# Attention unit epilogue: evacuation of the PSUM row sums shared between ScalarE and VectorE, with new semaphore counts and a simpler score order on TensorE

A Trainium2 kernel in raw Bass, reviewed for correctness before it was run.

## The reference

~~~python
import numpy as np
import jax
import jax.numpy as jnp
def _softmax(x, axis=-1):
    return jax.nn.softmax(x, axis=axis)
def _gelu(x):
    return jax.nn.gelu(x, approximate=True)
def _silu(x):
    return jax.nn.silu(x)
def _sigmoid(x):
    return jax.nn.sigmoid(x)
def _layernorm(x, axis=-1, eps=1e-05):
    m = jnp.mean(x, axis=axis, keepdims=True)
    v = jnp.var(x, axis=axis, keepdims=True)
    return (x - m) / jnp.sqrt(v + eps)
def _scatter_add(tgt, idx, src, axis=0):
    return tgt.at[idx].add(src)
def _segment_sum(src, seg, n):
    return jax.ops.segment_sum(src, seg, n)
kernel_name = 'mk_macaron_d1_jaxref_r4_947964'
def setup_inputs(seed: int=0):
    np.random.seed(seed)
    _w = jnp.asarray
    def _L0_attn_setup():
        import jax, jax.numpy as jnp
        import numpy as np
        B, S, E, H = (2, 512, 256, 16)
        HD = E // H
        def _rope_tables(seq_len, head_dim, dtype=jnp.float32):
            i = jnp.arange(head_dim // 2, dtype=dtype)
            angles = jnp.power(jnp.asarray(10000.0, dtype), 2.0 * i / head_dim)
            theta = jnp.arange(seq_len, dtype=dtype)[:, None] * angles[None, :]
            cos = jnp.cos(theta)[None, :, None, :]
            sin = jnp.sin(theta)[None, :, None, :]
            return (cos, sin)
        def _apply_rope(t, cos, sin):
            tr, ti = (t[..., 0::2], t[..., 1::2])
            out_r = tr * cos - ti * sin
            out_i = tr * sin + ti * cos
            return jnp.stack([out_r, out_i], axis=-1).reshape(t.shape)
        key = jax.random.key(seed)
        ks = jax.random.split(key, 5)
        x = jax.random.normal(ks[0], (B, S, E), dtype=jnp.float32)
        w_q = jax.random.normal(ks[1], (H * HD, E), dtype=jnp.float32) * 0.02
        w_k = jax.random.normal(ks[2], (H * HD, E), dtype=jnp.float32) * 0.02
        w_v = jax.random.normal(ks[3], (H * HD, E), dtype=jnp.float32) * 0.02
        w_o = jax.random.normal(ks[4], (E, H * HD), dtype=jnp.float32) * 0.02
        return {'x': x, 'w_q': w_q, 'w_k': w_k, 'w_v': w_v, 'w_o': w_o}
    _L0_attn_in = _L0_attn_setup()
    def _L0_ffn_setup():
        import jax, jax.numpy as jnp
        import numpy as np
        BLOCK = 16
        _GRID = jnp.array([0.0, 0.5, 1.0, 1.5, 2.0, 3.0, 4.0, 6.0], dtype=jnp.float32)
        _MID = jnp.array([0.25, 0.75, 1.25, 1.75, 2.5, 3.5, 5.0], dtype=jnp.float32)
        def fp4_quant_dequant(x):
            shape = x.shape
            xb = x.reshape(shape[:-1] + (shape[-1] // BLOCK, BLOCK))
            scale = jnp.max(jnp.abs(xb), axis=-1, keepdims=True) / 6.0
            scale = jnp.maximum(scale, jnp.float32(1e-12))
            xn = xb / scale
            idx = jnp.searchsorted(_MID, jnp.abs(xn))
            q = _GRID[idx] * jnp.sign(xn) * scale
            return q.reshape(shape)
        def fp4_linear(x, w):
            xq = fp4_quant_dequant(x)
            wq = fp4_quant_dequant(w)
            return jnp.einsum('bsk,nk->bsn', xq, wq)
        key = jax.random.key(seed)
        k1, k2, k3, k4 = jax.random.split(key, 4)
        H, I = (256, 704)
        x = jax.random.normal(k1, (4, 1024, H), dtype=jnp.float32)
        w_gate = jax.random.normal(k2, (I, H), dtype=jnp.float32) * 0.02
        w_up = jax.random.normal(k3, (I, H), dtype=jnp.float32) * 0.02
        w_down = jax.random.normal(k4, (H, I), dtype=jnp.float32) * 0.02
        return {'x': x, 'w_gate': w_gate, 'w_up': w_up, 'w_down': w_down}
    _L0_ffn_in = _L0_ffn_setup()
    _d = {'L0_attn_x': _L0_attn_in['x'], 'L0_attn_w_q': _L0_attn_in['w_q'], 'L0_attn_w_k': _L0_attn_in['w_k'], 'L0_attn_w_v': _L0_attn_in['w_v'], 'L0_attn_w_o': _L0_attn_in['w_o'], 'L0_ffn_w_gate': _L0_ffn_in['w_gate'], 'L0_ffn_w_up': _L0_ffn_in['w_up'], 'L0_ffn_w_down': _L0_ffn_in['w_down']}
    _x0 = _d['L0_attn_x']
    _d['L0_attn_x'] = jax.random.normal(jax.random.fold_in(jax.random.key(seed), 1), (1, 4096, 256), dtype=_x0.dtype)
    del _x0
    return _d
def reference(L0_attn_x, L0_attn_w_q, L0_attn_w_k, L0_attn_w_v, L0_attn_w_o, L0_ffn_w_gate, L0_ffn_w_up, L0_ffn_w_down):
    def _L0_attn_ref(x, w_q, w_k, w_v, w_o):
        import jax, jax.numpy as jnp
        import numpy as np
        B, S, E, H = (2, 512, 256, 16)
        HD = E // H
        def _rope_tables(seq_len, head_dim, dtype=jnp.float32):
            i = jnp.arange(head_dim // 2, dtype=dtype)
            angles = jnp.power(jnp.asarray(10000.0, dtype), 2.0 * i / head_dim)
            theta = jnp.arange(seq_len, dtype=dtype)[:, None] * angles[None, :]
            cos = jnp.cos(theta)[None, :, None, :]
            sin = jnp.sin(theta)[None, :, None, :]
            return (cos, sin)
        def _apply_rope(t, cos, sin):
            tr, ti = (t[..., 0::2], t[..., 1::2])
            out_r = tr * cos - ti * sin
            out_i = tr * sin + ti * cos
            return jnp.stack([out_r, out_i], axis=-1).reshape(t.shape)
        b, s, _ = x.shape
        q = (x @ w_q.T).reshape(b, s, H, HD)
        k = (x @ w_k.T).reshape(b, s, H, HD)
        v = (x @ w_v.T).reshape(b, s, H, HD)
        cos, sin = _rope_tables(s, HD, x.dtype)
        q = _apply_rope(q, cos, sin)
        k = _apply_rope(k, cos, sin)
        att = jnp.einsum('bqhd,bkhd->bhqk', q, k) / jnp.sqrt(jnp.asarray(HD, x.dtype))
        att = jax.nn.softmax(att, axis=-1)
        y = jnp.einsum('bhqk,bkhd->bqhd', att, v).reshape(b, s, H * HD)
        return y @ w_o.T
    def _L0_ffn_ref(x, w_gate, w_up, w_down):
        import jax, jax.numpy as jnp
        import numpy as np
        BLOCK = 16
        _GRID = jnp.array([0.0, 0.5, 1.0, 1.5, 2.0, 3.0, 4.0, 6.0], dtype=jnp.float32)
        _MID = jnp.array([0.25, 0.75, 1.25, 1.75, 2.5, 3.5, 5.0], dtype=jnp.float32)
        def fp4_quant_dequant(x):
            shape = x.shape
            xb = x.reshape(shape[:-1] + (shape[-1] // BLOCK, BLOCK))
            scale = jnp.max(jnp.abs(xb), axis=-1, keepdims=True) / 6.0
            scale = jnp.maximum(scale, jnp.float32(1e-12))
            xn = xb / scale
            idx = jnp.searchsorted(_MID, jnp.abs(xn))
            q = _GRID[idx] * jnp.sign(xn) * scale
            return q.reshape(shape)
        def fp4_linear(x, w):
            xq = fp4_quant_dequant(x)
            wq = fp4_quant_dequant(w)
            return jnp.einsum('bsk,nk->bsn', xq, wq)
        gate = fp4_linear(x, w_gate)
        y = fp4_linear(x, w_up)
        h = jax.nn.silu(gate) * y
        return fp4_linear(h, w_down)
    x = L0_attn_x
    x = x + 0.5 * _L0_ffn_ref(_layernorm(x, axis=-1), L0_ffn_w_gate, L0_ffn_w_up, L0_ffn_w_down)
    x = x + _L0_attn_ref(_layernorm(x, axis=-1), L0_attn_w_q, L0_attn_w_k, L0_attn_w_v, L0_attn_w_o)
    x = x + 0.5 * _L0_ffn_ref(_layernorm(x, axis=-1), L0_ffn_w_gate, L0_ffn_w_up, L0_ffn_w_down)
    return x
_drawn_inputs = setup_inputs
def setup_inputs(seed=0):
    import zlib
    import numpy as np
    out = dict(_drawn_inputs(seed))
    spreads = {}
    factors = {'L0_attn_w_q': 8.0, 'L0_attn_w_k': 8.0, 'L0_attn_w_v': 8.0, 'L0_attn_w_o': 8.0}
    for name, (base, spread) in spreads.items():
        noise = np.random.default_rng([zlib.crc32(name.encode()), seed]).standard_normal(out[name].shape)
        drawn = base * np.exp(spread * noise) if base else spread * noise
        out[name] = jnp.asarray(drawn.astype(out[name].dtype))
    for name, factor in factors.items():
        out[name] = (out[name] * factor).astype(out[name].dtype)
    return out
~~~

## The kernel before

This version passed the check below.

Parts that the change does not touch are left out, as marked.

~~~python
from contextlib import ExitStack
import concourse.bass as bass
from concourse import mybir
F32 = mybir.dt.float32
BF16 = mybir.dt.bfloat16
U32 = mybir.dt.uint32
ALU = mybir.AluOpType
ACT = mybir.ActivationFunctionType
AX = mybir.AxisListType
P = 128
TOK = 4096
E = 256
KE = E // P
NT = TOK // P
HEADS = 16
HD = E // HEADS
INNER = 704
BLOCK = 16
XB = E // BLOCK
HB = INNER // BLOCK
HALF = INNER // 2
WG = 88
NG = INNER // WG
KI = 6
LAST = INNER - 5 * P
EPS = 1e-5
NP = 3
Q_RUNS = [(0, 0, 3), (3, 0, 2), (5, 0, 1)]
K_RUNS = [(0, 0, 1), (1, 0, 1), (2, 0, 1), (3, 1, 1), (4, 1, 1), (5, 2, 1)]
ROWS = HD * 6
SHIFT = 2
QB = 512
NQB = TOK // QB
QT = QB // P
KT = TOK // P
UNITS = HEADS * NQB
VW = 32
EXPONENT = 0x7F800000
MAGIC = 1.5 * 2.0 ** 22
NUDGE = 1.0 - 2.0 ** -22
def wait(engine, sem, value):
    if not isinstance(value, int) or value > 0:
        engine.wait_ge(sem, value)
def blocks(ap):
    return ap.rearrange("p (b k) -> p b k", k=BLOCK)
class Quant:
    STEPS = 7
# ... lines 48 to 52 left out
def quantise(v, *quants):
    for k in range(Quant.STEPS + 1):
        for q in quants:
# ... lines 56 to 70 left out
            elif k == 6:
                ins = v.tensor_tensor(q.t, q.t, q.e, ALU.add)
            else:
                ins = v.tensor_tensor(q.codes, q.t, q.e, ALU.subtract)
            ins.then_inc(q.step if k < Quant.STEPS else q.done, 1)
class Layout:
    pass
def memory(nc, ctx):
    m = Layout()
    def sb(name, shape, dt=F32):
        return ctx.enter_context(nc.sbuf_tensor(name, shape, dt))
# ... lines 82 to 85 left out
    m.v = sb("v", [P, KT, HEADS, HD])
    m.y = sb("y", [P, UNITS, QT, HD])
    m.stats = sb("stats", [P, NT, 6])
    m.mean = sb("mean", [P, NT, 2])
    m.rstd = sb("rstd", [P, NT])
    return m
def prepare(nc, m, w_gate, w_up, w_down, x_in, ident_in):
    with ExitStack() as ctx:
        def sb(name, shape, dt=F32):
            return ctx.enter_context(nc.sbuf_tensor(name, shape, dt))
# ... lines 96 to 105 left out
        ps = ctx.enter_context(nc.psum_tensor("wp_ps", [P, 4, 4 * P], F32))
        s_load = [ctx.enter_context(nc.semaphore(f"wp_load{i}")) for i in range(4)]
        s_x = ctx.enter_context(nc.semaphore("wp_x"))
        s_step = ctx.enter_context(nc.semaphore("wp_step"))
        s_code = ctx.enter_context(nc.semaphore("wp_code"))
        s_quant = ctx.enter_context(nc.semaphore("wp_quant"))
        s_turn = ctx.enter_context(nc.semaphore("wp_turn"))
        s_copy = ctx.enter_context(nc.semaphore("wp_copy"))
# ... lines 114 to 123 left out
        for c in range(KI):
            n = P if c < KI - 1 else LAST
            for o in range(KE):
                turns.append((2, wd[:, o, c * P:c * P + n], P, n, m.w_dn[0:n, c, o * P:(o + 1) * P]))
# ... lines 128 to 163 left out
        def _(a):
            for n, (_, _, rows, cols, dst) in enumerate(turns):
                a.wait_ge(s_turn, n + 1)
                a.copy(dst, ps[0:cols, n % 4, 0:rows]).then_inc(s_copy, 1)
def layernorm_stats(nc, m, name):
    with ExitStack() as ctx:
        root = ctx.enter_context(nc.sbuf_tensor(name + "_root", [P, NT], F32))
        s_step = ctx.enter_context(nc.semaphore(name + "_step"))
        s_var = ctx.enter_context(nc.semaphore(name + "_var"))
        s_root = ctx.enter_context(nc.semaphore(name + "_root"))
# ... lines 174 to 186 left out
def ffn(nc, m, name, out=None):
    with ExitStack() as ctx:
        def sb(n, shape, dt=F32):
            return ctx.enter_context(nc.sbuf_tensor(f"{name}_{n}", shape, dt))
        def sem(n):
            return ctx.enter_context(nc.semaphore(f"{name}_{n}"))
# ... lines 193 to 203 left out
        ps_x = ctx.enter_context(nc.psum_tensor(name + "_ps_x", [P, 512], F32))
        ps_gu = ctx.enter_context(nc.psum_tensor(name + "_ps_gu", [P, 4, 512], F32))
        ps_h = ctx.enter_context(nc.psum_tensor(name + "_ps_h", [P, 2, 512], F32))
        ps_d = ctx.enter_context(nc.psum_tensor(name + "_ps_d", [P, 512], F32))
        s_x_step, s_h_step, s_xn = sem("x_step"), sem("h_step"), sem("xn")
        s_x_codes, s_x_quant, s_x_turn, s_x_copy = (sem("x_" + n) for n in ("codes", "quant", "turn", "copy"))
        s_gate, s_up, s_silu, s_h = sem("gate"), sem("up"), sem("silu"), sem("h")
        s_h_codes, s_h_quant, s_h_turn, s_h_copy = (sem("h_" + n) for n in ("codes", "quant", "turn", "copy"))
        s_down, s_added, s_out = sem("down"), sem("added"), sem("out")
        block = ctx.enter_context(nc.Block())
        gate = ps_gu[:, 0:2, 0:HALF]
        up = ps_gu[:, 2:4, 0:HALF]
        @block.vector
        def _(v):
# ... lines 218 to 257 left out
            for i in range(NT - 3, NT):
                hidden(i)
                if i == NT - 3:
                    quantise(v, h_codes(i), x_codes(i + 2))
                else:
                    quantise(v, h_codes(i))
                add(i - 2)
# ... lines 265 to 289 left out
        def _(pe):
# ... lines 291 to 310 left out
            def turn_h(i):
                pe.wait_ge(s_h_quant, i + 1)
                wait(pe, s_h_copy, i)
                for c in range(KI):
                    n = P if c < KI - 1 else LAST
                    mm = pe.transpose(ps_h[0:n, c // 4, (c % 4) * P:(c % 4 + 1) * P],
                                      h_q[:, c * P:c * P + n], m.ident[:])
                mm.then_inc(s_h_turn, 1)
            def down(i):
                pe.wait_ge(s_h_copy, i + 1)
                wait(pe, s_added, i)
                for c in range(KI):
                    n = P if c < KI - 1 else LAST
                    mm = pe.matmul(ps_d[:, 0:E], h_turned[0:n, c, :], m.w_dn[0:n, c, :],
                                   start=(c == 0), stop=(c == KI - 1))
# ... lines 326 to 345 left out
        def _(a):
            def copy_x(i):
                a.wait_ge(s_x_turn, i + 1)
                wait(a, s_up, i)
                a.copy(x_turned[:].rearrange("p k q -> p (k q)"), ps_x[:, 0:E]).then_inc(s_x_copy, 1)
            def silu_gate(i):
                a.wait_ge(s_gate, i + 1)
                wait(a, s_h, i)
                a.activation(silu[:].rearrange("p (a b) -> p a b", a=2), gate, ACT.Silu).then_inc(s_silu, 1)
            def copy_h(i):
                a.wait_ge(s_h_turn, i + 1)
                wait(a, s_down, i)
                a.copy(h_turned[:, 0:4, :].rearrange("p k q -> p (k q)"), ps_h[:, 0, :])
                a.copy(h_turned[:, 4, :], ps_h[:, 1, 0:P])
                a.copy(h_turned[0:LAST, 5, :], ps_h[0:LAST, 1, P:2 * P]).then_inc(s_h_copy, 1)
            copy_x(0)
            for i in range(2):
# ... lines 363 to 371 left out
            copy_h(NT - 1)
        if out is not None:
            @block.sync
            def _(sp):
# ... lines 376 to 379 left out
def project(nc, m, wqkv, cos_in, sin_in, q_parts, k_parts):
    with ExitStack() as ctx:
        def sb(n, shape, dt=F32):
            return ctx.enter_context(nc.sbuf_tensor("pj_" + n, shape, dt))
        def sem(n):
            return ctx.enter_context(nc.semaphore("pj_" + n))
        G = E // P
        J = 2 * G
# ... lines 388 to 391 left out
        straight, crossed, rot = (sb(n, [P, 2, 2 * E]) for n in ("straight", "crossed", "rot"))
        rest = sb("rest", [P, J, QB])
        parts = sb("parts", [P, J, NP, QB], BF16)
        ps_x = ctx.enter_context(nc.psum_tensor("pj_ps_x", [P, 512], F32))
        ps_v = ctx.enter_context(nc.psum_tensor("pj_ps_v", [P, 512], F32))
        ps_qk = ctx.enter_context(nc.psum_tensor("pj_ps_qk", [P, 2, 2 * E], F32))
        ps_job = ctx.enter_context(nc.psum_tensor("pj_ps_job", [P, J, QB], F32))
        s_load, s_norm, s_turn, s_copy, s_qkv, s_vcopy = (
            sem(n) for n in ("load", "norm", "turn", "copy", "qkv", "vcopy"))
        s_prod, s_rot, s_rturn, s_p0, s_rest, s_p1, s_p2 = (
            sem(n) for n in ("prod", "rot", "rturn", "p0", "rest", "p1", "p2"))
        s_put = [sem(f"put{j}") for j in range(J)]
        block = ctx.enter_context(nc.Block())
        def heads(ap):
# ... lines 406 to 421 left out
        def _(pe):
# ... lines 423 to 447 left out
            def chunk(c, first=False, last=False):
                for t in range(QT):
                    n = QT * c + t
                    qkv(n, t)
                    if not (last and t == QT - 1):
                        turn_x(n + 1, (t + 1) % QT)
                    if not (first and t == 0):
                        turn_rot(n - 1, (t - 1) % QT, c if t else c - 1)
            pe.wait_ge(s_load, 48)
            turn_x(0, 0)
# ... lines 458 to 463 left out
        def _(v):
# ... lines 465 to 484 left out
            def chunk(c, first=False, last=False):
                for t in range(QT):
                    n = QT * c + t
                    if not (last and t >= QT - 2):
                        normalise(n + 2, (t + 2) % QT)
                    rotate(n, t)
                    if t == 0 and not first:
                        rests(c - 1)
            v.wait_ge(s_load, 48)
# ... lines 494 to 501 left out
        def _(g):
# ... lines 503 to 506 left out
                g.tensor_tensor(rot[:, b, :], straight[:, b, :], crossed[:, b, :], ALU.add).then_inc(s_rot, 1)
            def third(c, j):
                g.wait_ge(s_p1, J * c + j + 1)
                g.tensor_tensor(parts[:, j, 2, :], rest[:, j, :], parts[:, j, 1, :],
                                ALU.subtract).then_inc(s_p2, 1)
            def chunk(c, first=False):
                for t in range(QT):
                    add(QT * c + t, t)
                    if not first:
                        if t in (1, 2):
                            third(c - 1, 2 * t - 2)
                            third(c - 1, 2 * t - 1)
            chunk(0, first=True)
            with g.Fori(1, NQB) as c:
                chunk(c)
            for j in range(J):
                third(NQB - 1, j)
        @block.scalar
        def _(a):
            def copy_x(n, t):
                a.wait_ge(s_turn, n + 1)
                wait(a, s_qkv, n - QT + 1)
                a.copy(x_turned[:, t, :, :].rearrange("p k q -> p (k q)"), ps_x[:, 0:E]).then_inc(s_copy, 1)
            def copy_v(n):
                a.wait_ge(s_qkv, n + 1)
                a.copy(m.v[:, n, :, :].rearrange("p h d -> p (h d)"), ps_v[:, 0:E]).then_inc(s_vcopy, 1)
            def first_part(c, j):
                if j == 0:
                    a.wait_ge(s_rturn, QT * (c + 1))
                wait(a, s_put[j], 16 * c)
                a.copy(parts[:, j, 0, :], ps_job[:, j, :]).then_inc(s_p0, 1)
            def second_part(c, j):
                a.wait_ge(s_rest, J * c + j + 1)
                a.copy(parts[:, j, 1, :], rest[:, j, :]).then_inc(s_p1, 1)
            def chunk(c, first=False, last=False):
                for t in range(QT):
                    n = QT * c + t
                    if not (last and t == QT - 1):
                        copy_x(n + 1, (t + 1) % QT)
                    copy_v(n)
                    if not first:
                        if t == 0:
                            for j in range(J):
                                first_part(c - 1, j)
                        elif t < 3:
                            second_part(c - 1, 2 * t - 2)
                            second_part(c - 1, 2 * t - 1)
            copy_x(0, 0)
            chunk(0, first=True)
            with a.Fori(1, NQB - 1) as c:
                chunk(c)
            chunk(NQB - 1, last=True)
            for j in range(J):
                first_part(NQB - 1, j)
            for j in range(J):
                second_part(NQB - 1, j)
def attend(nc, m, q_parts, k_parts):
    with ExitStack() as ctx:
        def sb(n, shape, dt=F32):
            return ctx.enter_context(nc.sbuf_tensor("at_" + n, shape, dt))
        def sem(n):
            return ctx.enter_context(nc.semaphore("at_" + n))
        keys = sb("keys", [P, 2, TOK], BF16)
        q_max = sb("q_max", [P, 2, QB], BF16)
        q_exp = sb("q_exp", [P, 2, QB], BF16)
        vh = sb("vh", [P, 2, KT, VW])
        probs = sb("probs", [P, 8, QB])
        maxes = sb("maxes", [P, 2, QT, 4])
        neg = sb("neg", [P, QT])
        shift = sb("shift", [P, 32], BF16)
        shift_t = sb("shift_t", [P, 2, 32], BF16)
        sums = sb("sums", [P, QB])
        total = sb("total", [P, QT, HD + 1])
        inv = sb("inv", [P, QT])
        warm = sb("warm", [P, 1])
        ps_max = ctx.enter_context(nc.psum_tensor("at_ps_max", [P, 2, 1024], F32))
        ps_exp = ctx.enter_context(nc.psum_tensor("at_ps_exp", [P, 3, 512], F32))
        ps_sum = ctx.enter_context(nc.psum_tensor("at_ps_sum", [P, 512], F32))
        s_init = sem("init")
        s_keys = [sem("keys0"), sem("keys1")]
        s_q_max = [sem("q_max0"), sem("q_max1")]
        s_q_exp = [sem("q_exp0"), sem("q_exp1")]
        s_scored, s_reduced = sem("scored"), sem("reduced")
        s_neg, s_parts, s_shift = (sem(n) for n in ("neg", "parts", "shift"))
        s_shifted = sem("shifted")
        s_exp = sem("exp")
        s_weighted = sem("weighted")
        s_total, s_inv = sem("total"), sem("inv")
        s_sums, s_turned, s_y = sem("sums"), sem("turned"), sem("y")
        s_vh, s_vh_one = sem("vh"), sem("vh_one")
        block = ctx.enter_context(nc.Block())
        Q_LOADS = 16 * len(Q_RUNS)
        Q_EXP_LOADS = Q_LOADS + 16 * 4
        K_LOADS = 16 * len(K_RUNS)
        PAIRS = 16
        GROUPS = KT // 4
        EXP_BANK = (0, 1, 0, 2)
        TURN = 4
        def max_slot(u, pair, slot):
            if isinstance(u, int) and u < 2:
                return pair % 2
            return (slot + pair + (pair >= TURN)) % 2
        def sum_slot(slot):
            return (slot + TURN) % 2
        @block.sync
        def _(sp):
            def load_keys(h, slot):
                for row, first, n in K_RUNS:
                    sp.dma_start(keys[row * HD:(row + n) * HD, slot, :],
                                 k_parts[h, first:first + n, :, :]).then_inc(s_keys[slot], 16)
            def load_q(buffer, sems, h, j, slot):
                for row, first, n in Q_RUNS:
                    sp.dma_start(buffer[row * HD:(row + n) * HD, slot, :],
                                 q_parts[h + j // NQB, j % NQB, first:first + n, :, :]).then_inc(sems[slot], 16)
            def put_shift(u, slot):
                sp.wait_ge(s_shift, u + 1)
                for b in range(4):
                    sp.dma_start(q_exp[ROWS:ROWS + SHIFT, slot, :]
                                 .rearrange("s (i q) -> s i q", i=QT)[:, :, 32 * b:32 * b + 32],
                                 shift_t[32 * b:32 * b + SHIFT * QT, slot, :]).then_inc(s_q_exp[slot], 16)
            def step(h, j, slot, last=False):
                u = NQB * h + j
                r = j % 2
                if j == 1 and not last:
                    wait(sp, s_shifted, KT * NQB * h)
                    load_keys(h + 1, 1 - slot)
                if not (last and j >= NQB - 3):
                    sp.wait_ge(s_scored, PAIRS * (u + 2))
                    load_q(q_max, s_q_max, h, j + 3, (r + 1) % 2)
                if not (last and j == NQB - 1):
                    wait(sp, s_shifted, KT * u)
                    load_q(q_exp, s_q_exp, h, j + 1, (r + 1) % 2)
                    put_shift(u + 1, (r + 1) % 2)
            load_keys(0, 0)
            for u in range(2):
                load_q(q_max, s_q_max, 0, u, u)
            sp.wait_ge(s_scored, PAIRS)
            load_q(q_max, s_q_max, 0, 2, 0)
            load_q(q_exp, s_q_exp, 0, 0, 0)
            put_shift(0, 0)
            for j in range(NQB):
                step(0, j, 0)
            with sp.Fori(0, HEADS // 2 - 1) as pair:
                for slot in (1, 0):
                    for j in range(NQB):
                        step(2 * pair + 2 - slot, j, slot)
            for j in range(NQB):
                step(HEADS - 1, j, 1, last=True)
        @block.gpsimd
        def _(g):
            g.memset(keys[ROWS:P, :, :], 1.0).then_inc(s_init, 1)
            g.wait_ge(s_init, 1)
            g.memset(shift[:], 0.0).then_inc(s_init, 1)
            g.memset(sums[:], 0.0).then_inc(s_sums, 1)
            for slot in range(2):
                g.memset(vh[:, slot, :, HD:HD + 1], 1.0).then_inc(s_vh_one, 1)
                g.memset(vh[:, slot, :, HD + 1:VW], 0.0).then_inc(s_vh_one, 1)
            for slot in range(2):
                g.tensor_copy(vh[:, slot, :, 0:HD], m.v[:, :, slot, :]).then_inc(s_vh, 1)
            def split(u):
                g.wait_ge(s_neg, 2 * u + 2)
                g.tensor_tensor(shift[:, QT:2 * QT], neg[:], shift[:, 0:QT], ALU.subtract).then_inc(s_parts, 1)
            def copy_v(h, slot):
                g.wait_ge(s_weighted, GROUPS * NQB * (h - 1))
                g.tensor_copy(vh[:, slot, :, 0:HD], m.v[:, :, h, :]).then_inc(s_vh, 1)
            for u in range(NQB + 4):
                split(u)
            with g.Fori(1, HEADS // 2 - 1) as pair:
                for slot in range(2):
                    copy_v(2 * pair + slot, slot)
                    for j in range(NQB):
                        split(NQB * (2 * pair - 1 + slot) + 4 + j)
            for slot in range(2):
                copy_v(HEADS - 2 + slot, slot)
                for u in range(NQB * (HEADS - 3 + slot) + 4, NQB * (HEADS - 2 + slot) + 4):
                    split(u)
            for u in range(UNITS - NQB + 4, UNITS):
                split(u)
        @block.tensor
        def _(pe):
            def score(u, n, slot, key_slot):
                i, c = n // 8, n % 8
                pair = n // 2
                if n % 2 == 0:
                    first = isinstance(u, int) and u < 2
                    if pair == TURN + 1 and not first:
                        pe.wait_ge(s_total, u)
                    else:
                        wait(pe, s_reduced, PAIRS * u + pair - (0 if pair == TURN and not first else 1))
                mm = pe.matmul(ps_max[:, max_slot(u, pair, slot), (n % 2) * 512:(n % 2 + 1) * 512],
                               q_max[0:ROWS, slot, i * P:(i + 1) * P],
                               keys[0:ROWS, key_slot, c * 512:(c + 1) * 512], start=True, stop=True)
                if n % 2:
                    mm.then_inc(s_scored, 1)
            def shifted(u, t, slot, key_slot):
                wait(pe, s_exp, KT * u + t + (1, -1)[t % 2])
                pe.matmul(ps_exp[:, EXP_BANK[t % 4], :], keys[0:ROWS + SHIFT, key_slot, t * P:(t + 1) * P],
                          q_exp[0:ROWS + SHIFT, slot, :], start=True, stop=True).then_inc(s_shifted, 1)
            def weigh(u, g, vslot):
                pe.wait_ge(s_exp, KT * u + 4 * g + 4 + 2)
                if g == 0:
                    pe.wait_ge(s_sums, u + 1)
                for q in range(4):
                    t = 4 * g + q
                    mm = pe.matmul(ps_sum[32 * q:32 * q + VW, :], vh[:, vslot, t, :], probs[:, t % 8, :],
                                   start=(g == 0), stop=(g == GROUPS - 1), tile_position=(0, 32 * q))
                mm.then_inc(s_weighted, 1)
            def finish(u, slot, reduced):
                pe.wait_ge(s_sums, u + 2)
                pe.wait_ge(s_total, u + 2)
                pe.wait_ge(s_reduced, reduced)
                for i in range(QT):
                    mm = pe.transpose(ps_max[:, slot, i * P:(i + 1) * P], sums[:, i * P:(i + 1) * P], m.ident[:])
                mm.then_inc(s_turned, 1)
            def begin(u, r, k, uses, before=None, k_before=None):
                pe.wait_ge(s_q_exp[r], Q_EXP_LOADS * (uses + 1))
                for q in range(4):
                    shifted(u, q, r, k)
                    if q == 1 and before is not None:
                        weigh(before, GROUPS - 1, k_before)
            def step(h, u, r, k, half, uses, tail=None):
                score_k = k if tail is None else 1 - k
                score_keys = half + 1 if tail is None else half + 1 + k
                pe.wait_ge(s_vh, h + 1)
                pe.wait_ge(s_q_max[r], Q_LOADS * (uses + 2))
                pe.wait_ge(s_keys[score_k], K_LOADS * score_keys)
                for g in range(1, GROUPS + 1):
                    ahead = 1 if g == 1 else 0
                    if g < GROUPS:
                        for q in range(4):
                            shifted(u, 4 * g + q, r, k)
                            if q == 1:
                                for n in range(ahead):
                                    score(u + 2, 4 * (g - 1) + n, r, score_k)
                                weigh(u, g - 1, k)
                                if 2 * (g - 1) == TURN:
                                    finish(u - 1, sum_slot(r), PAIRS * (u + 2) + TURN - 1)
                    else:
                        begin(u + 1, 1 - r, 1 - k if tail == 1 else k, uses + r, u, k)
                    for n in range(ahead, 4):
                        score(u + 2, 4 * (g - 1) + n, r, score_k)
            def last_step(u, r, k, uses, more):
                for g in range(1, GROUPS):
                    for q in range(4):
                        shifted(u, 4 * g + q, r, k)
                        if q == 1:
                            weigh(u, g - 1, k)
                    if 2 * g == TURN:
                        finish(u - 1, sum_slot(r), PAIRS * UNITS)
                if more:
                    begin(u + 1, 1 - r, k, uses + r, u, k)
                else:
                    weigh(u, GROUPS - 1, k)
                    finish(u, sum_slot(1 - r), PAIRS * UNITS)
            pe.wait_ge(s_init, 2)
            pe.wait_ge(s_vh_one, 4)
            pe.wait_ge(s_keys[0], K_LOADS)
            for u in range(2):
                pe.wait_ge(s_q_max[u], Q_LOADS)
                for n in range(2 * PAIRS):
                    score(u, n, u, 0)
            begin(0, 0, 0, 0)
            def head(h, k, half, last=False):
                with pe.Fori(0, NQB // 2 - 1) as j:
                    for r in range(2):
                        step(h, NQB * h + 2 * j + r, r, k, half, (NQB // 2) * h + j)
                for r in range(2):
                    u, uses = NQB * h + NQB - 2 + r, (NQB // 2) * h + NQB // 2 - 1
                    if last:
                        last_step(u, r, k, uses, more=(r == 0))
                    else:
                        step(h, u, r, k, half, uses, tail=r)
            with pe.Fori(0, HEADS // 2 - 1) as half:
                for k in range(2):
                    head(2 * half + k, k, half)
            half = HEADS // 2 - 1
            head(2 * half, 0, half)
            head(2 * half + 1, 1, half, last=True)
        @block.scalar
        def _(a):
            a.activation(warm[:], m.ident[:, 0:1], ACT.Exp).then_inc(s_exp, 2)
            def copy_sums(u):
                a.wait_ge(s_weighted, GROUPS * (u + 1))
                a.wait_ge(s_turned, u + 1)
                a.copy(sums[:], ps_sum[:]).then_inc(s_sums, 1)
            def unit(u):
                for t in range(KT):
                    a.wait_ge(s_shifted, KT * u + t + 1)
                    if t % 4 == 0:
                        wait(a, s_weighted, GROUPS * u + t // 4 - 1)
                    a.activation(probs[:, t % 8, :], ps_exp[:, EXP_BANK[t % 4], :], ACT.Exp, scale=0.25).then_inc(s_exp, 1)
                    if t == 3 and (not isinstance(u, int) or u > 0):
                        copy_sums(u - 1)
            unit(0)
            with a.Fori(1, UNITS) as u:
                unit(u)
            copy_sums(UNITS - 1)
        @block.vector
        def _(v):
            v.memset(inv[:], 0.0).then_inc(s_total, 2)
            def transposed_shift(u, slot, before):
                v.wait_ge(s_parts, u + 1)
                wait(v, s_q_exp[slot], Q_EXP_LOADS * before)
                v.transpose(shift_t[:, slot, :], shift[:]).then_inc(s_shift, 1)
            def add_groups(u, slot):
                v.wait_ge(s_turned, u + 2)
                wait(v, s_y, u)
                v.tensor_reduce(total[:], ps_max[:, slot, 0:512]
                                .rearrange("p (i g d) -> p i d g", i=QT, g=4)[:, :, 0:HD + 1, :],
                                AX.X, ALU.add).then_inc(s_total, 1)
            def invert(u):
                v.wait_ge(s_total, u + 3)
                v.reciprocal(inv[:], total[:, :, HD]).then_inc(s_inv, 1)
            def divide(u):
                v.wait_ge(s_inv, u + 1)
                v.tensor_tensor(m.y[:, u, :, :], total[:, :, 0:HD],
                                inv[:].unsqueeze(2).to_broadcast([P, QT, HD]), ALU.mult).then_inc(s_y, 1)
            def negate(u, slot):
                v.wait_ge(s_reduced, PAIRS * (u + 1))
                wait(v, s_shift, u)
                v.tensor_reduce(neg[:], maxes[:, slot, :, :], AX.X, ALU.max, negate=True).then_inc(s_neg, 1)
                v.tensor_reduce(shift[:, 0:QT], maxes[:, slot, :, :], AX.X, ALU.max, negate=True).then_inc(s_neg, 1)
            def maximum(u, slot, pair, done=None):
                more = not isinstance(u, int) or u > 0
                for n in range(PAIRS):
                    v.wait_ge(s_scored, PAIRS * u + n + 1)
                    v.tensor_reduce(maxes[:, slot, n // 4, n % 4:n % 4 + 1], ps_max[:, max_slot(u, n, slot), :],
                                    AX.X, ALU.max).then_inc(s_reduced, 1)
                    if n == TURN + 1 and more:
                        negate(u - 1, 1 - slot)
                    if n == TURN + 3 and more:
                        transposed_shift(u - 1, 1 - slot, pair + slot - 1)
                    if done is not None:
                        if n == TURN - 1:
                            add_groups(done, sum_slot(slot))
                        if n == TURN + 5:
                            invert(done)
                        if n == TURN + 7:
                            divide(done)
            maximum(0, 0, 0)
            maximum(1, 1, 0)
            maximum(2, 0, 1)
            maximum(3, 1, 1, 0)
            with v.Fori(2, UNITS // 2) as pair:
                for r in range(2):
                    maximum(2 * pair + r, r, pair, 2 * pair + r - 3)
            negate(UNITS - 1, 1)
            transposed_shift(UNITS - 1, 1, UNITS // 2 - 1)
            for u, slot in ((UNITS - 3, 0), (UNITS - 2, 1), (UNITS - 1, 0)):
                add_groups(u, sum_slot(slot))
                invert(u)
                divide(u)
def add_attention(nc, m, wo):
    with ExitStack() as ctx:
        def sb(n, shape, dt=F32):
            return ctx.enter_context(nc.sbuf_tensor("wo_" + n, shape, dt))
        def sem(n):
            return ctx.enter_context(nc.semaphore("wo_" + n))
        w = sb("w", [P, KE, E])
        tile = sb("tile", [P, QT, HEADS, HD])
        turned = sb("turned", [P, QT, KE * P])
        ps_t = ctx.enter_context(nc.psum_tensor("wo_ps_t", [P, QT, 512], F32))
        ps_o = ctx.enter_context(nc.psum_tensor("wo_ps_o", [P, QT, 512], F32))
        s_w, s_tile, s_turn, s_copy, s_out, s_add = (sem(n) for n in ("w", "tile", "turn", "copy", "out", "add"))
        block = ctx.enter_context(nc.Block())
        y = m.y[:].rearrange("p (h c) i d -> p h c i d", c=NQB)
        @block.sync
        def _(sp):
            sp.dma_start(w[:], wo.rearrange("(k p) n -> p k n", p=P)).then_inc(s_w, 16)
        @block.tensor
        def _(pe):
            def chunk(c):
                for i in range(QT):
                    n = QT * c + i
                    pe.wait_ge(s_tile, n + 1)
                    wait(pe, s_copy, n - QT + 1)
                    for k in range(KE):
                        mm = pe.transpose(ps_t[:, i, k * P:(k + 1) * P],
                                          tile[:, i, :, :].rearrange("p h d -> p (h d)")[:, k * P:(k + 1) * P],
                                          m.ident[:])
                    mm.then_inc(s_turn, 1)
                for i in range(QT):
                    n = QT * c + i
                    pe.wait_ge(s_copy, n + 1)
                    wait(pe, s_add, n - QT + 1)
                    for k in range(KE):
                        mm = pe.matmul(ps_o[:, i, 0:E], turned[:, i, k * P:(k + 1) * P], w[:, k, :],
                                       start=(k == 0), stop=(k == KE - 1))
                    mm.then_inc(s_out, 1)
            pe.wait_ge(s_w, 16)
            chunk(0)
            with pe.Fori(1, NQB) as c:
                chunk(c)
        @block.scalar
        def _(a):
            def chunk(c):
                for i in range(QT):
                    n = QT * c + i
                    a.wait_ge(s_turn, n + 1)
                    wait(a, s_out, n - QT + 1)
                    a.copy(turned[:, i, :], ps_t[:, i, 0:E]).then_inc(s_copy, 1)
            chunk(0)
            with a.Fori(1, NQB) as c:
                chunk(c)
        @block.gpsimd
        def _(g):
            def chunk(c):
                for i in range(QT):
                    n = QT * c + i
                    wait(g, s_turn, n - QT + 1)
                    g.tensor_copy(tile[:, i, :, :], y[:, :, c, i, :]).then_inc(s_tile, 1)
            chunk(0)
            with g.Fori(1, NQB) as c:
                chunk(c)
        @block.vector
        def _(v):
            def chunk(c):
                for i in range(QT):
                    n = QT * c + i
                    v.wait_ge(s_out, n + 1)
                    v.tensor_tensor(m.x[:, n, :], ps_o[:, i, 0:E], m.x[:, n, :], ALU.add).then_inc(s_add, 1)
                    v.wait_ge(s_add, n + 1)
                    v.bn_stats(m.stats[:, n, :], m.x[:, n, :])
            with v.Fori(0, NQB) as c:
                chunk(c)
def macaron(nc, x, w_gate, w_up, w_down, wqkv, wo, cos, sin, ident, out):
    q_parts = nc.dram_tensor("q_parts", [NP, E, TOK], BF16).ap()
    k_parts = nc.dram_tensor("k_parts", [NP, E, TOK], BF16).ap()
    with ExitStack() as ctx:
        m = memory(nc, ctx)
        prepare(nc, m, w_gate, w_up, w_down, x, ident)
        layernorm_stats(nc, m, "ln1")
        ffn(nc, m, "ffn1")
        layernorm_stats(nc, m, "ln2")
        project(nc, m, wqkv, cos, sin, *(a.rearrange("n (g d) (c q) -> c g d n q", d=P, q=QB)
                                         for a in (q_parts, k_parts)))
        attend(nc, m, q_parts.rearrange("n (h d) (c q) -> h c n d q", d=HD, q=QB),
               k_parts.rearrange("n (h d) q -> h n d q", d=HD))
        add_attention(nc, m, wo)
        layernorm_stats(nc, m, "ln3")
        ffn(nc, m, "ffn2", out.rearrange("(t p) k -> t p k", p=P))
def kernel(**inputs):
# ... lines 949 to 966 left out
    args = {n: nc.dram_tensor("in_" + n, a.shape, mybir.dt.from_np(a.dtype), kind="ExternalInput").ap()
            for n, a in arrays.items()}
    out = nc.dram_tensor("out", (TOK, E), F32, kind="ExternalOutput").ap()
# ... lines 970 to 973 left out
~~~

## The change

The copy of the weighted sums from `ps_sum` to `sums` sat entirely on ScalarE, which also runs every exponential of the attention. This version gives columns 0 to 255 to VectorE, just after the thirteenth-index maximum of the unit two ahead, and leaves columns 256 to 511 on ScalarE. `s_sums` now counts two per unit, so TensorE waits for both halves before it overwrites `ps_sum` or transposes `sums`. With the copy shorter, the early score that filled the wait in the first group is dropped.

~~~diff
--- before.py
+++ after.py
@@ -591,9 +591,10 @@
         s_shifted = sem("shifted")
         s_exp = sem("exp")
         s_weighted = sem("weighted")
         s_total, s_inv = sem("total"), sem("inv")
-        s_sums, s_turned, s_y = sem("sums"), sem("turned"), sem("y")
+        s_sums = sem("sums")
+        s_turned, s_y = sem("turned"), sem("y")
         s_vh, s_vh_one = sem("vh"), sem("vh_one")
         block = ctx.enter_context(nc.Block())
         Q_LOADS = 16 * len(Q_RUNS)
         Q_EXP_LOADS = Q_LOADS + 16 * 4
@@ -601,8 +602,9 @@
         PAIRS = 16
         GROUPS = KT // 4
         EXP_BANK = (0, 1, 0, 2)
         TURN = 4
+        COPY = PAIRS - 3
         def max_slot(u, pair, slot):
             if isinstance(u, int) and u < 2:
                 return pair % 2
             return (slot + pair + (pair >= TURN)) % 2
@@ -656,9 +658,9 @@
         def _(g):
             g.memset(keys[ROWS:P, :, :], 1.0).then_inc(s_init, 1)
             g.wait_ge(s_init, 1)
             g.memset(shift[:], 0.0).then_inc(s_init, 1)
-            g.memset(sums[:], 0.0).then_inc(s_sums, 1)
+            g.memset(sums[:], 0.0).then_inc(s_sums, 2)
             for slot in range(2):
                 g.memset(vh[:, slot, :, HD:HD + 1], 1.0).then_inc(s_vh_one, 1)
                 g.memset(vh[:, slot, :, HD + 1:VW], 0.0).then_inc(s_vh_one, 1)
             for slot in range(2):
@@ -704,16 +706,16 @@
                           q_exp[0:ROWS + SHIFT, slot, :], start=True, stop=True).then_inc(s_shifted, 1)
             def weigh(u, g, vslot):
                 pe.wait_ge(s_exp, KT * u + 4 * g + 4 + 2)
                 if g == 0:
-                    pe.wait_ge(s_sums, u + 1)
+                    pe.wait_ge(s_sums, 2 * u + 2)
                 for q in range(4):
                     t = 4 * g + q
                     mm = pe.matmul(ps_sum[32 * q:32 * q + VW, :], vh[:, vslot, t, :], probs[:, t % 8, :],
                                    start=(g == 0), stop=(g == GROUPS - 1), tile_position=(0, 32 * q))
                 mm.then_inc(s_weighted, 1)
             def finish(u, slot, reduced):
-                pe.wait_ge(s_sums, u + 2)
+                pe.wait_ge(s_sums, 2 * u + 4)
                 pe.wait_ge(s_total, u + 2)
                 pe.wait_ge(s_reduced, reduced)
                 for i in range(QT):
                     mm = pe.transpose(ps_max[:, slot, i * P:(i + 1) * P], sums[:, i * P:(i + 1) * P], m.ident[:])
@@ -730,21 +732,18 @@
                 pe.wait_ge(s_vh, h + 1)
                 pe.wait_ge(s_q_max[r], Q_LOADS * (uses + 2))
                 pe.wait_ge(s_keys[score_k], K_LOADS * score_keys)
                 for g in range(1, GROUPS + 1):
-                    ahead = 1 if g == 1 else 0
                     if g < GROUPS:
                         for q in range(4):
                             shifted(u, 4 * g + q, r, k)
                             if q == 1:
-                                for n in range(ahead):
-                                    score(u + 2, 4 * (g - 1) + n, r, score_k)
                                 weigh(u, g - 1, k)
                                 if 2 * (g - 1) == TURN:
                                     finish(u - 1, sum_slot(r), PAIRS * (u + 2) + TURN - 1)
                     else:
                         begin(u + 1, 1 - r, 1 - k if tail == 1 else k, uses + r, u, k)
-                    for n in range(ahead, 4):
+                    for n in range(4):
                         score(u + 2, 4 * (g - 1) + n, r, score_k)
             def last_step(u, r, k, uses, more):
                 for g in range(1, GROUPS):
                     for q in range(4):
@@ -787,9 +786,9 @@
             a.activation(warm[:], m.ident[:, 0:1], ACT.Exp).then_inc(s_exp, 2)
             def copy_sums(u):
                 a.wait_ge(s_weighted, GROUPS * (u + 1))
                 a.wait_ge(s_turned, u + 1)
-                a.copy(sums[:], ps_sum[:]).then_inc(s_sums, 1)
+                a.copy(sums[:, QB // 2:QB], ps_sum[:, QB // 2:QB]).then_inc(s_sums, 1)
             def unit(u):
                 for t in range(KT):
                     a.wait_ge(s_shifted, KT * u + t + 1)
                     if t % 4 == 0:
@@ -807,8 +806,12 @@
             def transposed_shift(u, slot, before):
                 v.wait_ge(s_parts, u + 1)
                 wait(v, s_q_exp[slot], Q_EXP_LOADS * before)
                 v.transpose(shift_t[:, slot, :], shift[:]).then_inc(s_shift, 1)
+            def copy_sums(u):
+                v.wait_ge(s_weighted, GROUPS * (u + 1))
+                v.wait_ge(s_turned, u + 1)
+                v.tensor_copy(sums[:, 0:QB // 2], ps_sum[:, 0:QB // 2]).then_inc(s_sums, 1)
             def add_groups(u, slot):
                 v.wait_ge(s_turned, u + 2)
                 wait(v, s_y, u)
                 v.tensor_reduce(total[:], ps_max[:, slot, 0:512]
@@ -842,8 +845,10 @@
                         if n == TURN + 5:
                             invert(done)
                         if n == TURN + 7:
                             divide(done)
+                    if n == COPY and (not isinstance(u, int) or u > 1):
+                        copy_sums(u - 2)
             maximum(0, 0, 0)
             maximum(1, 1, 0)
             maximum(2, 0, 1)
             maximum(3, 1, 1, 0)
@@ -852,8 +857,10 @@
                     maximum(2 * pair + r, r, pair, 2 * pair + r - 3)
             negate(UNITS - 1, 1)
             transposed_shift(UNITS - 1, 1, UNITS // 2 - 1)
             for u, slot in ((UNITS - 3, 0), (UNITS - 2, 1), (UNITS - 1, 0)):
+                if u > UNITS - 3:
+                    copy_sums(u)
                 add_groups(u, sum_slot(slot))
                 invert(u)
                 divide(u)
 def add_attention(nc, m, wo):
~~~

## The check

The check is the build for the chip, then a run in the instruction-level simulator with its race detector on. The run must end, and the outputs must be finite and agree with the reference within bounds. The ways it can end:

A. it passes
B. a data race: two accesses to the same memory (SBUF, PSUM or DRAM) that nothing orders, a PSUM bank conflict among them
C. a semaphore race: a wait that different increments can meet, or an increment or clear that is not ordered with a wait and can change what the wait sees
D. deadlock or hang: instructions wait on each other for ever, whether the build finds the cycle, the simulator stops, or the run times out
E. NaN or inf turns up in an output or on the way
F. wrong values: finite, but they differ from the reference by more than the check allows
G. a read of memory that was never written or still holds another tile's data, or an access out of bounds
H. the build refuses the kernel: no space, an operand or instruction that the hardware rules do not allow, or a check of the builder such as low-precision accumulation
I. the chip stops the program with an error

## The review, before the run

**Counts on `s_sums`.** The memset adds 2 and each unit adds 1 from ScalarE and 1 from VectorE. `weigh(u, 0)` waits for `2 * u + 2`, and `finish(u)` waits for `2 * u + 4`.

Two increments from one engine could stand in for one from each only if an engine ran a unit ahead. Both copies of unit u wait for `s_weighted >= GROUPS * (u + 1)`. That needs `weigh(u, 0)`, which needs both copies of u-1. All waits are on even values, so the order within a pair is immaterial. Safe by induction.

**Trips.**
- ScalarE copies units 0..126 at `t == 3` of the next unit, then 127.
- VectorE copies 0 and 1 in `maximum(2)` and `maximum(3)`, 2..125 in the loop (u = 4..127), and 126 and 127 in the tail.
- That is 128 each. The final value is 2 + 256 = 258, which is what `finish(127)` waits for.

**Deadlock.** VectorE blocks in `maximum(u+2)` after n = 13 until `weigh(u, 7)`.
- PE scores pair 13 at g = 7 and reaches that weigh inside `begin(u + 1)` at g = 8.
- `begin` needs `put_shift(u + 1)`, whose transpose VectorE issued at n = 7 of the same `maximum`.
- Pairs 14 and 15 come after the weigh and need only 13 and 14 reductions.
- In the tail, `finish(125)` needs copies through 125, done in `maximum(127)`. `copy_sums(126)` precedes `add_groups(126)`, and 127 likewise.
- `finish(-1)` needs `s_sums >= 2` and `s_total >= 1`, both met at start.

No cycle found.

**`sums` in SBUF.** The halves are disjoint. Both writers wait for `s_turned >= u + 1`, which is `finish(u-1)` because of the dummy `finish(-1)`. The memset is ordered through `weigh(0, 0)`. Safe.

**`ps_sum` against TensorE.** Reads follow the last weigh through `s_weighted`. The next write waits for both halves. Safe.

**Removed `ahead`.** Scores keep their order. At g = 3, `finish` still falls after pair 3 and before pair 4, so the `max_slot` rotation holds. Values are the same; the copy is plain fp32 on all 128 written partitions.

**`ps_sum`, ScalarE against VectorE.** This place deserves the least trust. `ps_sum` is `[P, 512]` F32, exactly one 2 KiB bank. `a.copy(sums[:, QB // 2:QB], ps_sum[:, QB // 2:QB])` and `v.tensor_copy(sums[:, 0:QB // 2], ps_sum[:, 0:QB // 2])` read that bank in all four quadrants. Both are released by the same `s_weighted` and `s_turned` values.

Nothing orders one after the other:
- ScalarE's copy follows the exponential of tile 3 of u+1. That needs only `shifted(u+1, 3)` from `begin`, which does not wait for VectorE's copy.
- VectorE's copy follows reduction 13 of u+2, scored at g = 7, before `begin`. It does not wait for ScalarE's copy.
- The first instruction that sees both is `weigh(u+1, 0)`, later than either.

Splitting by columns does not separate them. The Trainium skill's PSUM page states that two engines on one bank and quadrant at once collide even when both read and the columns are disjoint, and that the hardware raises an error instead of arbitrating.

By the skill's cost table, a maximum costs about 1.2 µs on VectorE and an exponential about 0.57 µs on ScalarE. Both copies fall due within a few microseconds of `weigh(u, 7)`, so real overlap in 128 units is plausible. In the other parts of `attend`, each PSUM bank has one reading engine.

If the detector counts only pairs with a write, the version passes, since the other suspicions close. A detector that dislikes two unordered incrementers on one semaphore would report `s_sums`, though every wait takes the full sum.

Chances: A 23%, B 62%, C 9%, D 2%, E 0.5%, F 1.5%, G 0.5%, H 1%, I 0.5%.

Forecast: B

## The result

The version failed with a data race.

~~~text
PsumBankConflict: PSUM bank conflict (core 0): Activation READ(at_ps_sum) and the earlier DVE READ(at_ps_sum) both use PSUM bank 7, partitions 0-31, and nothing orders them: the earlier instruction is DVE instruction #978 and engine Activation is only synchronized with DVE instructions through #975. Two engines may not access one 2048-byte PSUM bank within the same 32-partition quadrant at the same time, reads included and whether or not their bytes overlap (here partitions 0-127 on DVE and 0-127 on Activation): the bank is one single-ported RAM per partition and the hardware does not arbitrate. On trn2 the NEFF runs to completion and NRT reports TRAINIUM_NC_ERROR_TYPE_PSUM_COLLISION (NRT_EXEC_COMPLETED_WITH_ERR, code 1004), a colliding read can return corrupted data and a colliding Activation or DVE write is mostly dropped; measured for every pairing of a PE write, an Activation read or write and a DVE read or write in one block, clean across quadrants and across banks. Order the two with a semaphore wait, or put them on different banks. (neuron-cc's scheduler fences such pairs, in a pass concourse does not run; Tile serializes the accesses to each PSUM bank.)
Prior Instruction I-7205 : DVE TensorCopy wait:S[at_turned]>=1 out=[dt.float32@at_sums_set:[[512, 128], [1, 256]]] in=[dt.float32@at_ps_sum_set:[[512, 128], [1, 256]]]  update:S[at_sums]++1
Current Instruction I-6960 : ACT TensorCopy wait:S[at_turned]>=R[Activation_Activation___fori_6930_i_snap_6933] out=[dt.float32@at_sums_set+256:[[512, 128], [1, 256]]] in=[dt.float32@at_ps_sum_set+256:[[512, 128], [1, 256]]]  update:S[at_sums]++1
~~~

## The repair

A later version passed the same check. Against the failing version:

~~~diff
--- before.py
+++ after.py
@@ -586,20 +586,19 @@
         s_keys = [sem("keys0"), sem("keys1")]
         s_q_max = [sem("q_max0"), sem("q_max1")]
         s_q_exp = [sem("q_exp0"), sem("q_exp1")]
         s_scored, s_reduced = sem("scored"), sem("reduced")
         s_neg, s_parts, s_shift = (sem(n) for n in ("neg", "parts", "shift"))
         s_shifted = sem("shifted")
         s_exp = sem("exp")
         s_weighted = sem("weighted")
         s_total, s_inv = sem("total"), sem("inv")
-        s_sums = sem("sums")
-        s_turned, s_y = sem("turned"), sem("y")
+        s_sums, s_turned, s_y = sem("sums"), sem("turned"), sem("y")
         s_vh, s_vh_one = sem("vh"), sem("vh_one")
         block = ctx.enter_context(nc.Block())
         Q_LOADS = 16 * len(Q_RUNS)
         Q_EXP_LOADS = Q_LOADS + 16 * 4
         K_LOADS = 16 * len(K_RUNS)
         PAIRS = 16
         GROUPS = KT // 4
         EXP_BANK = (0, 1, 0, 2)
         TURN = 4
@@ -653,19 +652,19 @@
                     for j in range(NQB):
                         step(2 * pair + 2 - slot, j, slot)
             for j in range(NQB):
                 step(HEADS - 1, j, 1, last=True)
         @block.gpsimd
         def _(g):
             g.memset(keys[ROWS:P, :, :], 1.0).then_inc(s_init, 1)
             g.wait_ge(s_init, 1)
             g.memset(shift[:], 0.0).then_inc(s_init, 1)
-            g.memset(sums[:], 0.0).then_inc(s_sums, 2)
+            g.memset(sums[:], 0.0).then_inc(s_sums, 1)
             for slot in range(2):
                 g.memset(vh[:, slot, :, HD:HD + 1], 1.0).then_inc(s_vh_one, 1)
                 g.memset(vh[:, slot, :, HD + 1:VW], 0.0).then_inc(s_vh_one, 1)
             for slot in range(2):
                 g.tensor_copy(vh[:, slot, :, 0:HD], m.v[:, :, slot, :]).then_inc(s_vh, 1)
             def split(u):
                 g.wait_ge(s_neg, 2 * u + 2)
                 g.tensor_tensor(shift[:, QT:2 * QT], neg[:], shift[:, 0:QT], ALU.subtract).then_inc(s_parts, 1)
             def copy_v(h, slot):
@@ -701,26 +700,26 @@
                 if n % 2:
                     mm.then_inc(s_scored, 1)
             def shifted(u, t, slot, key_slot):
                 wait(pe, s_exp, KT * u + t + (1, -1)[t % 2])
                 pe.matmul(ps_exp[:, EXP_BANK[t % 4], :], keys[0:ROWS + SHIFT, key_slot, t * P:(t + 1) * P],
                           q_exp[0:ROWS + SHIFT, slot, :], start=True, stop=True).then_inc(s_shifted, 1)
             def weigh(u, g, vslot):
                 pe.wait_ge(s_exp, KT * u + 4 * g + 4 + 2)
                 if g == 0:
-                    pe.wait_ge(s_sums, 2 * u + 2)
+                    pe.wait_ge(s_sums, u + 1)
                 for q in range(4):
                     t = 4 * g + q
                     mm = pe.matmul(ps_sum[32 * q:32 * q + VW, :], vh[:, vslot, t, :], probs[:, t % 8, :],
                                    start=(g == 0), stop=(g == GROUPS - 1), tile_position=(0, 32 * q))
                 mm.then_inc(s_weighted, 1)
             def finish(u, slot, reduced):
-                pe.wait_ge(s_sums, 2 * u + 4)
+                pe.wait_ge(s_sums, u + 2)
                 pe.wait_ge(s_total, u + 2)
                 pe.wait_ge(s_reduced, reduced)
                 for i in range(QT):
                     mm = pe.transpose(ps_max[:, slot, i * P:(i + 1) * P], sums[:, i * P:(i + 1) * P], m.ident[:])
                 mm.then_inc(s_turned, 1)
             def begin(u, r, k, uses, before=None, k_before=None):
                 pe.wait_ge(s_q_exp[r], Q_EXP_LOADS * (uses + 1))
                 for q in range(4):
                     shifted(u, q, r, k)
@@ -778,45 +777,38 @@
             with pe.Fori(0, HEADS // 2 - 1) as half:
                 for k in range(2):
                     head(2 * half + k, k, half)
             half = HEADS // 2 - 1
             head(2 * half, 0, half)
             head(2 * half + 1, 1, half, last=True)
         @block.scalar
         def _(a):
             a.activation(warm[:], m.ident[:, 0:1], ACT.Exp).then_inc(s_exp, 2)
-            def copy_sums(u):
-                a.wait_ge(s_weighted, GROUPS * (u + 1))
-                a.wait_ge(s_turned, u + 1)
-                a.copy(sums[:, QB // 2:QB], ps_sum[:, QB // 2:QB]).then_inc(s_sums, 1)
             def unit(u):
                 for t in range(KT):
                     a.wait_ge(s_shifted, KT * u + t + 1)
                     if t % 4 == 0:
                         wait(a, s_weighted, GROUPS * u + t // 4 - 1)
                     a.activation(probs[:, t % 8, :], ps_exp[:, EXP_BANK[t % 4], :], ACT.Exp, scale=0.25).then_inc(s_exp, 1)
-                    if t == 3 and (not isinstance(u, int) or u > 0):
-                        copy_sums(u - 1)
             unit(0)
             with a.Fori(1, UNITS) as u:
                 unit(u)
-            copy_sums(UNITS - 1)
         @block.vector
         def _(v):
             v.memset(inv[:], 0.0).then_inc(s_total, 2)
             def transposed_shift(u, slot, before):
                 v.wait_ge(s_parts, u + 1)
                 wait(v, s_q_exp[slot], Q_EXP_LOADS * before)
                 v.transpose(shift_t[:, slot, :], shift[:]).then_inc(s_shift, 1)
             def copy_sums(u):
                 v.wait_ge(s_weighted, GROUPS * (u + 1))
                 v.wait_ge(s_turned, u + 1)
-                v.tensor_copy(sums[:, 0:QB // 2], ps_sum[:, 0:QB // 2]).then_inc(s_sums, 1)
+                v.tensor_copy(sums[:], ps_sum[:]).then_inc(s_sums, 1)
             def add_groups(u, slot):
                 v.wait_ge(s_turned, u + 2)
                 wait(v, s_y, u)
                 v.tensor_reduce(total[:], ps_max[:, slot, 0:512]
                                 .rearrange("p (i g d) -> p i d g", i=QT, g=4)[:, :, 0:HD + 1, :],
                                 AX.X, ALU.add).then_inc(s_total, 1)
             def invert(u):
                 v.wait_ge(s_total, u + 3)
                 v.reciprocal(inv[:], total[:, :, HD]).then_inc(s_inv, 1)
~~~

## Which parts matter

Each of these was run through the same check:

- the repair without its part at lines 595 to 596 (from `s_sums = sem("sums")`) of the failing version: passed the check
- the repair without its part at lines 787 to 790 (from `def copy_sums(u):`) of the failing version: passed the check
- only the part of the repair at lines 662 to 662 (from `g.memset(sums[:], 0.0).then_inc(s_sums, 2)`) of the failing version: deadlocked ("DeadlockException: Deadlock detected! / simulate(): machine quiescent with 40 timeline(s) still parked — deadlock: /   core 0 I-1885: parked on SemWait { wait: SyncWait { sync_type: semaphore, id: 162, ant_name: Some("at_shift"), wait_mode: sem_ge_imm, wait_value: Some(2), wait_reg: None }, receive_overhead_ns: 0 }")
- only the part of the repair at lines 797 to 798 (from `if t == 3 and (not isinstance(u, int) or u > 0):`) of the failing version: deadlocked ("DeadlockException: Deadlock detected! / simulate(): machine quiescent with 39 timeline(s) still parked — deadlock: /   core 0 I-1904: parked on SemWait { wait: SyncWait { sync_type: semaphore, id: 162, ant_name: Some("at_shift"), wait_mode: sem_ge_imm, wait_value: Some(3), wait_reg: None }, receive_overhead_ns: 0 }")
- the repair without its part at lines 662 to 662 (from `g.memset(sums[:], 0.0).then_inc(s_sums, 2)`) of the failing version: failed with a data race ("PsumBankConflict: PSUM bank conflict (core 0): PE WRITE(at_ps_sum) and the earlier DVE READ(at_ps_sum) both use PSUM bank 7, partitions 0-31, and nothing orders them: the earlier instruction is DVE instruction #978 and engine PE is only synchronized with DVE instructions through #977. Two engines may not access one 2048-byte PSUM bank within the same 32-partition quadrant at the same time, reads included and whether or not their bytes overlap (here partitions 0-127 on DVE and 0-31 on PE): the bank is one single-ported RAM per partition and the hardware d")
- the repair without its part at lines 710 to 717 (from `pe.wait_ge(s_sums, 2 * u + 2)`) of the failing version: deadlocked ("DeadlockException: Deadlock detected! / simulate(): machine quiescent with 40 timeline(s) still parked — deadlock: /   core 0 I-1885: parked on SemWait { wait: SyncWait { sync_type: semaphore, id: 162, ant_name: Some("at_shift"), wait_mode: sem_ge_imm, wait_value: Some(2), wait_reg: None }, receive_overhead_ns: 0 }")

## Why

**The fault.** These two lines read the same PSUM tile on two engines:

- ScalarE: `a.copy(sums[:, QB // 2:QB], ps_sum[:, QB // 2:QB])`
- VectorE: `v.tensor_copy(sums[:, 0:QB // 2], ps_sum[:, 0:QB // 2])`

`ps_sum` is `[P, 512]` F32, so it fills one 2048-byte bank, bank 7 in the message. Both halves cover partitions 0-127. Both copies of unit u wait for the same `s_weighted` and `s_turned` values, and neither waits for the other.

**Which copies.** The VectorE copy waits for `S[at_turned]>=1`, and `u + 1` is 1 only for `copy_sums(0)`, called in `maximum(2, 0, 1)`. The ScalarE copy is in its loop and must be the first trip, u = 1, also copying unit 0. From trip 2 on, the copy needs `s_weighted >= 16`. That lies behind `weigh(1, 0)`, whose wait `s_sums >= 4` already covers VectorE's copy of unit 0.

**The arithmetic of #975.**
1. In `step` for u = 0, TensorE at g = 7 scores pairs 12 and 13 of unit 2. Pair 13 waits for `s_reduced >= 32 + 13 - 1 = 44`, which is reduction n = 11 of `maximum(2)`.
2. `begin(1)` follows and issues `weigh(0, 7)` and `shifted(1, 3)`. ScalarE's copy comes after the exponential of that tile, so it knows VectorE only through n = 11.
3. VectorE then does n = 12, n = 13 and `copy_sums(0)`. With n = 11 as #975, those are #976, #977 and #978.

The run without the memset part confirms the count. There TensorE has also scored pair 15, which waits for 46, or n = 13, and the message says "through #977".

**The repair.** ScalarE's calls go, and VectorE copies the whole tile with `v.tensor_copy(sums[:], ps_sum[:])`. Bank 7 then has one reader. It is ordered after TensorE by `s_weighted`, and before the next write by `s_sums`. This removes the unordered pair, so it is a cure and not a silenced check.

The counts must follow, and the runs show it:
- Only the memset changed: `weigh(0, 0)` wants 2, `s_sums` holds 1, and the copies need `s_weighted`. TensorE stops before it scores unit 2, so `at_shift` never reaches 2. The repair without lines 710 to 717 gives the same message for the same reason.
- Only the ScalarE call removed: 2 + 1 = 3, while `weigh(1, 0)` wants 4. Unit 3 is not scored, and `at_shift` stays below 3.
- Repair without the memset part: the first 2 alone satisfies `weigh(1, 0)`, so TensorE writes bank 7 while VectorE's read is unordered.

The `s_sums` declaration and the unused ScalarE `copy_sums` definition do not matter: the repair passes with either of those two parts left out. The dropped `ahead` scores and the `COPY` placement stay in the passing version.

**Not settled.** Widening VectorE's copy and removing the final ScalarE `copy_sums(UNITS - 1)` were not tested alone. By the code, without the widening columns 256 to 511 of `sums` stay zero and `reciprocal` meets zeros (not run). Keeping the split with a wait between the copies, or splitting by 32-partition quadrants, is also not run. The failing run stopped at its first error, so it does not show whether two engines incrementing `s_sums` would have drawn a further complaint.

## On a chip

Yes, if the two copies overlap in time: the Trainium skill's PSUM page reports ScalarE and VectorE reads of one bank and quadrant, disjoint columns included, raising a collision error with status 1004 and mostly returning wrong data. The code leaves the order open, but nothing shown measures how often the copies would overlap on a chip.

## The review in hindsight

The review was right in letter and place. The deciding step was to list what releases each copy. ScalarE's copy follows an exponential that "needs only `shifted(u+1, 3)` from `begin`, which does not wait for VectorE's copy", and VectorE's copy "does not wait for ScalarE's copy". It then saw that the first waiter on both, `weigh(u+1, 0)`, comes after either, and that "Splitting by columns does not separate them", since the unit of conflict is bank and quadrant.

No run shown contradicts its closed suspicions, though the failing run stopped at the copies of unit 0. Its induction on `s_sums` fits a run that got past `weigh(0, 0)` with the counts as written, and the dropped `ahead` scores stay in the version that passed. It kept 23% for a detector that ignores read-read pairs; the tool text says "reads included and whether or not their bytes overlap". No real flaw shows.

## What to carry to other kernels

When a PSUM evacuation is split between ScalarE and VectorE, compare bank and 32-partition quadrant, not columns: two reads of one bank and quadrant need an order just as a write and a read do. A shared release condition and a later common waiter do not order the two halves against each other. When the number of increments per unit changes, recheck the initial increment and every wait on that semaphore; the part runs here deadlocked or raced when only some of them moved.
